# A change to a kernel

A Trainium2 kernel in raw Bass. Each change is traced through the code before it is run; then its result is given, and at the end why.

## The reference

~~~python
import numpy as np
import jax
import jax.numpy as jnp
def _softmax(x, axis=-1):
    return jax.nn.softmax(x, axis=axis)
def _gelu(x):
    return jax.nn.gelu(x, approximate=True)
def _silu(x):
    return jax.nn.silu(x)
def _sigmoid(x):
    return jax.nn.sigmoid(x)
def _layernorm(x, axis=-1, eps=1e-05):
    m = jnp.mean(x, axis=axis, keepdims=True)
    v = jnp.var(x, axis=axis, keepdims=True)
    return (x - m) / jnp.sqrt(v + eps)
def _scatter_add(tgt, idx, src, axis=0):
    return tgt.at[idx].add(src)
def _segment_sum(src, seg, n):
    return jax.ops.segment_sum(src, seg, n)
kernel_name = 'mk_rec_standalone_d1_rec_r8_61f274'
def setup_inputs(seed: int=0):
    np.random.seed(seed)
    _w = jnp.asarray
    def _rec_inputs():
        import jax
        import jax.numpy as jnp
        _rk = jax.random.key(seed)
        r_x_emb = -0.000849101 + 1.0004 * jax.random.normal(jax.random.fold_in(_rk, 1), (512, 39, 16), jnp.float32)
        return r_x_emb
    r_x_emb = _rec_inputs()
    def _L0_rec_setup():
        import jax, jax.numpy as jnp
        import numpy as np
        NUM_FIELD = 39
        CIN_SIZE = [128, 128]
        EMBED_DIM = 16
        BATCH = 256
        key = jax.random.key(seed)
        k1, k2, k3 = jax.random.split(key, 3)
        x_emb = jax.random.normal(k1, (BATCH, NUM_FIELD, EMBED_DIM), dtype=jnp.float32)
        W0 = jax.random.normal(k2, (CIN_SIZE[0], NUM_FIELD * NUM_FIELD), dtype=jnp.float32) * 0.02
        W1 = jax.random.normal(k3, (CIN_SIZE[1], CIN_SIZE[0] * NUM_FIELD), dtype=jnp.float32) * 0.02
        return {'x_emb': x_emb, 'W0': W0, 'W1': W1}
    _L0_rec_all = _L0_rec_setup()
    _L0_rec_in = {k: v for k, v in _L0_rec_all.items() if k in ('W0', 'W1')}
    del _L0_rec_all
    return {'r_x_emb': r_x_emb, 'L0_rec_W0': _L0_rec_in['W0'], 'L0_rec_W1': _L0_rec_in['W1']}
def reference(r_x_emb, L0_rec_W0, L0_rec_W1):
    import jax
    import jax.numpy as jnp
    def _L0_rec_ref(x_emb, W0, W1):
        import jax, jax.numpy as jnp
        import numpy as np
        NUM_FIELD = 39
        CIN_SIZE = [128, 128]
        EMBED_DIM = 16
        BATCH = 256
        B, F, D = x_emb.shape
        x = x_emb
        outs = []
        for W in (W0, W1):
            last = x.shape[1]
            inter = (x[:, :, None, :] * x_emb[:, None, :, :]).reshape(B, last * F, D)
            x = jnp.einsum('bid,hi->bhd', inter, W)
            outs.append(x.sum(axis=-1))
        return jnp.concatenate(outs, axis=-1)
    y = _L0_rec_ref(r_x_emb, L0_rec_W0, L0_rec_W1)
    return y
_drawn_inputs = setup_inputs
def setup_inputs(seed=0):
    import zlib
    import numpy as np
    out = dict(_drawn_inputs(seed))
    spreads = {}
    factors = {}
    for name, (base, spread) in spreads.items():
        noise = np.random.default_rng([zlib.crc32(name.encode()), seed]).standard_normal(out[name].shape)
        drawn = base * np.exp(spread * noise) if base else spread * noise
        out[name] = jnp.asarray(drawn.astype(out[name].dtype))
    for name, factor in factors.items():
        out[name] = (out[name] * factor).astype(out[name].dtype)
    return out
~~~

## The kernel

This version passes the check below. Lines that stand in the diff are not repeated here, as marked.

~~~python
from contextlib import ExitStack
import concourse.bass as bass
import numpy as np
from concourse import mybir
F32 = mybir.dt.float32
F32R = mybir.dt.float32r
ALU = mybir.AluOpType
ACT = mybir.ActivationFunctionType
P = 128
B = 512
F = 39
D = 16
H = 128
COLS = B * D
CW = 512
CHUNKS = COLS // CW
GROUP = P // D
GROUPS = CW // P
FO = F + 1
GW = GROUP * FO
FULL = 6
# ... lines 22 to 32 stand in the diff
SQUARE_ROWS = (0, 32, 64, 96)
def plan_pairs():
    room = {i: FULL * ROW_FIELD.count(i) for i in range(F)}
    owned = {i: [] for i in range(F)}
    def place(pair, seen):
        for i in sorted(set(pair), key=lambda i: len(owned[i]) - room[i]):
            if i in seen:
                continue
            seen.add(i)
            if len(owned[i]) < room[i]:
                owned[i].append(pair)
                return True
            for other in list(owned[i]):
                if other[0] != other[1] and place(other, seen):
                    owned[i].remove(other)
                    owned[i].append(pair)
                    return True
        return False
    for i in range(F):
        for j in range(i + 1, F):
            assert place((i, j), set())
    squares = [i for i in range(F) if not place((i, i), set())]
    assert len(squares) == F * (F + 1) // 2 - FULL * P
    pairs = []
# ... lines 57 to 63 stand in the diff
            return ctx.enter_context(nc.sbuf_tensor(name, shape, dt))
        def ps(name, shape):
# ... lines 66 to 87 stand in the diff
        with nc.sbuf_tensor("z", [P, FULL, CW], F32) as z:
            pass
        z_low = sb("z_low", [P, FULL, CW], F32R)
        x1 = sb("x1", [P, CW])
        x1t_high = sb("x1t_high", [P, CW], F32R)
        x1t_low = sb("x1t_low", [P, CW], F32R)
# ... lines 94 to 107 stand in the diff
        ident_loaded = sem("ident_loaded")
        ones_loaded = sem("ones_loaded")
        w0_loaded = [sem(f"w0_loaded{n}") for n in range(2)]
        w1_loaded = sem("w1_loaded")
        w0_summed = sem("w0_summed")
        weights_high = sem("weights_high")
# ... lines 114 to 121 stand in the diff
        xg_high_done = sem("xg_high_done")
        xg_low_done = sem("xg_low_done")
        blocks_loaded = [sem(f"blocks_loaded{k}") for k in range(2)]
        placed_done = sem("placed_done")
        z_done = sem("z_done")
        squares_done = sem("squares_done")
        high_done = sem("high_done")
        low_a_done = sem("low_a_done")
        low_b_done = sem("low_b_done")
        step_done = sem("step_done")
        x1_out = sem("x1_out")
        last_x1_out = sem("last_x1_out")
        x1_turned = sem("x1_turned")
# ... lines 135 to 163 stand in the diff
        def following(m, k):
            return (m, 1) if k == 0 else (m + 1, 0)
# ... lines 166 to 190 stand in the diff
                if load_next:
                    load_xg(c + 2, k)
                if seen(m, k) == 0:
                    sp.wait_ge(blocks_ones, 1)
                if seen(m, k) >= 2:
                    sp.wait_ge(p_done, GROUPS * (c - 1))
                for b in range(GROUP):
# ... lines 198 to 215 stand in the diff
            sp.dma_start(ident[:, :], identity[:, :]).then_inc(ident_loaded, 16)
# ... lines 217 to 244 stand in the diff
                pool.wait_ge(xg_high_done, c + 1)
                if seen(m, k) >= 2:
                    pool.wait_ge(blocks_loaded[k], 16 * GROUP * m)
                pool.tensor_tensor(xg[:, k, 1], xg_in[:, k], xg[:, k, 0].bitcast(F32), ALU.subtract)\
                    .then_inc(xg_low_done, 1)
            def low(m, k, s):
                c = 2 * m + k
                pool.wait_ge(high_done, STEPS * c + s + 1)
                t = 2 * s + 1
                pool.tensor_tensor(z_low[:, t, :], z[:, t, :], z_high[:, t, :].bitcast(F32), ALU.subtract)\
                    .then_inc(low_b_done, 1)
            def chunk(m, k, split_next=True, more=True):
                c = 2 * m + k
                pool.wait_ge(x_low_done, min(c + 2, CHUNKS) if isinstance(c, int) else c + 2)
                low(m, k, 1)
                split_xg(m, k)
                low(m, k, 2)
                pool.wait_ge(high_done, STEPS * c + STEPS)
                pool.wait_ge(low_b_done, STEPS * c + STEPS - 1)
                lower = z_high[64:P, TILES - 1, :]
                pool.tensor_tensor(lower, squares[64:P, :], lower.bitcast(F32), ALU.subtract)\
                    .then_inc(low_b_done, 1)
                if more:
                    pool.wait_ge(low_b_done, STEPS * c + STEPS)
                    low(*following(m, k), 0)
                if split_next:
                    pool.wait_ge(low_b_done, STEPS * c + STEPS + 1)
                    split_x(m + 1, k)
            pool.memset(blocks[:, :, :, :, :].bitcast(F32), 0.0).then_inc(blocks_zero, 1)
            low(0, 0, 0)
            pool.wait_ge(blocks_zero, 1)
            pool.wait_ge(low_b_done, 1)
            pool.wait_ge(x_low_done, 1)
            split_x(0, 1)
            chunk(0, 0)
            chunk(0, 1)
            with pool.Fori(1, END) as m:
                chunk(m, 0)
                chunk(m, 1)
            chunk(END, 0, split_next=False)
            chunk(END, 1, split_next=False, more=False)
        @block.scalar
# ... lines 287 to 296 stand in the diff
                if seen(m, k) >= 2:
                    act.wait_ge(blocks_loaded[k], 16 * GROUP * m)
                act.activation(xg[:, k, 0], xg_in[:, k], ACT.Copy).then_inc(xg_high_done, 1)
            def high(m, k, s):
                c = 2 * m + k
                act.wait_ge(z_done, 3 * c + s + 1)
                tiles = slice(2 * s, 2 * s + 2)
                act.activation(z_high[:, tiles, :], z[:, tiles, :], ACT.Copy)\
# ... lines 305 to 317 stand in the diff
                if seen(m, k) >= 1:
                    act.wait_ge(x1_turned, c)
                act.activation(x1[:, 0:cols], x1_acc[k][:, 0:cols], ACT.Copy).then_inc(x1_out, 1)
            def turned_to_high(m, k):
                c = 2 * m + k
                act.wait_ge(x1_turned, c + 1)
                if seen(m, k) >= 1:
                    act.wait_ge(p_done, GROUPS * c)
                act.activation(x1t_high[:, :], turned[k][:, :], ACT.Copy).then_inc(turned_high, 1)
            def last_turned_to_high(half):
                act.wait_ge(x1_turned, CHUNKS + half)
                if half == 0:
# ... lines 330 to 381 stand in the diff
            def split_w0(part, tiles):
# ... lines 383 to 394 stand in the diff
            act.activation(blocks[:, :, 0, :, F::FO],
                           ones8[:, :].unsqueeze(1).unsqueeze(1).to_broadcast([P, 2, GROUPS, GROUP]),
# ... lines 397 to 435 stand in the diff
                t = 2 * s
                dve.tensor_tensor(z_low[:, t, :], z[:, t, :], z_high[:, t, :].bitcast(F32), ALU.subtract)\
                    .then_inc(low_a_done, 1)
            def turned_to_low(m, k):
                dve.wait_ge(turned_high, 2 * m + k + 1)
                dve.tensor_tensor(x1t_low[:, :], turned[k][:, :], x1t_high[:, :].bitcast(F32), ALU.subtract)\
                    .then_inc(turned_low, 1)
            def last_turned_to_low(half):
                dve.wait_ge(turned_high, CHUNKS + half)
# ... lines 445 to 497 stand in the diff
                    .then_inc(w0_summed, 1)
            def split_w0(part, tiles):
                dve.wait_ge(weights_high, part + 1)
                dve.tensor_tensor(w0_low[:, tiles, :], w0_in[:, 0, tiles], w0_high[:, tiles, :].bitcast(F32),
                                  ALU.subtract).then_inc(weights_low, 1)
            dve.memset(x1[:, :], 0.0).then_inc(zeros_ready, 1)
            dve.wait_ge(x_high_done, 1)
# ... lines 505 to 543 stand in the diff
                c = 2 * m + k
                if s == 2:
# ... lines 546 to 557 stand in the diff
                c = 2 * m + k
                if s == 0 and seen(m, k) >= 2:
                    pe.wait_ge(turned_low, c - 1)
                pe.wait_ge(low_b_done, STEPS * c + s + 1)
                acc = x1_acc[k][:, :]
                if seen(m, k) == 0 and s <= 1:
                    pe.wait_ge(weights_low, W0_DONE if s else 1)
                if s == STEPS - 1:
                    mm = pe.matmul(acc, w0_high[:, FULL, :], z_high[:, FULL, :], start=False, stop=True)
                else:
                    pe.wait_ge(low_a_done, 3 * c + s + 1)
                    for t in (2 * s, 2 * s + 1):
                        pe.matmul(acc, w0_high[:, t, :], z_high[:, t, :], start=(t == 0), stop=False)
                        pe.matmul(acc, w0_high[:, t, :], z_low[:, t, :], start=False, stop=False)
                        mm = pe.matmul(acc, w0_low[:, t, :], z_high[:, t, :], start=False, stop=False)
                mm.then_inc(step_done, 1)
            def turn_x1(m, k):
                if seen(m, k) == 0:
                    pe.wait_ge(ident_loaded, 16)
                pe.wait_ge(x1_out, 2 * m + k + 1)
                for g in range(GROUPS):
                    at = slice(g * P, (g + 1) * P)
                    mm = pe.transpose(turned[k][:, at], x1[:, at], ident[:, :])
                mm.then_inc(x1_turned, 1)
            def turn_last_x1():
                for half, out_of_acc in enumerate((x1_out, last_x1_out)):
                    pe.wait_ge(out_of_acc, 1 if half else CHUNKS)
                    for g in range(GROUPS // 2):
                        at = (half * GROUPS // 2 + g) * P
                        mm = pe.transpose(last_turned[half][:, g * P:(g + 1) * P], x1[:, at:at + P],
                                          ident[:, :])
                    mm.then_inc(x1_turned, 1)
            def group(m, k, g, acc=None):
                c = 2 * m + k
                if g == 0:
                    pe.wait_ge(turned_low, c + 1)
                    pe.wait_ge(blocks_loaded[k], 16 * GROUP * (m + 1))
# ... lines 595 to 659 stand in the diff
    x, w0, w1 = (np.asarray(a) for a in (r_x_emb, L0_rec_W0, L0_rec_W1))
    pairs, squares = plan_pairs()
    placing = np.zeros((P, TILES - SENT, P), np.float32)
    for p in range(P):
        for t in range(SENT, FULL):
            placing[[pairs[p][t][1], 64 + pairs[p][t][1]], t - SENT, p] = 1
    for at in SQUARE_ROWS:
        for n, i in enumerate(squares):
            placing[[i, 64 + i], FULL - SENT, at + n] = 1
    owner = np.repeat(np.eye(GROUP, dtype=np.float32), D, axis=0)
    w0 = w0.reshape(H, F, F)
    w0_pairs = np.zeros((P, 2, TILES, H), np.float32)
    for p in range(P):
        for t, (i, j) in enumerate(pairs[p]):
            w0_pairs[p, 0, t] = w0[:, i, j]
            if i != j:
                w0_pairs[p, 1, t] = w0[:, j, i]
    for at in SQUARE_ROWS:
# ... lines 678 to 688 stand in the diff
        "owner": owner,
        "w0": w0_pairs,
        "w1": w1.reshape(H, H, F).transpose(1, 2, 0),
    }
    ins = {name: np.ascontiguousarray(a) for name, a in ins.items()}
    nc = bacc.Bacc("TRN2", target_bir_lowering=False, num_devices=1)
    args = [nc.dram_tensor(name, a.shape, F32, kind="ExternalInput").ap() for name, a in ins.items()]
    out = nc.dram_tensor("out_t", (2 * H, B), F32, kind="ExternalOutput").ap()
    build(nc, *args, out)
    r = run_bass_kernel_spmd(nc, [ins], core_ids=[0])
    return np.ascontiguousarray(r.results[0]["out_t"].T)
~~~

## The check

Each version is built for the chip and then run in the instruction-level simulator with its race detector on. The run must end, and the outputs must be finite and agree with the reference within bounds. A version can fail by a data race, a semaphore race, a deadlock, NaN or inf, wrong values, a read of memory that it has not written, or a refusal by the build. The simulator fills memory that was never written with NaN and refuses most reads of bytes that still belong to an earlier tile.

## Change 1, to the kernel above

~~~diff
--- before.py
+++ after.py
@@ -22,11 +22,11 @@
 TILES = FULL + 1
 STEPS = TILES // 2 + 1
 HALF = B // 2
-SENT = 2
-PUTS = STEPS - 1
-HC = CHUNKS // 2
-CB = B // CHUNKS
+SENT = 4
+PUTS = 2
+XW = (1 + SENT) * CW
 WARM = 3
+FIELDS_A_CHUNK = 4
 XS = 3
 ROW_FIELD = (list(range(F)) + list(range(64 - F)) + list(range(F)) + list(range(64 - F, F)))
 ROW_FIELD += list(range(P - len(ROW_FIELD)))
@@ -57,7 +57,7 @@
     for i in ROW_FIELD:
         pairs.append([(i, sum(pair) - i) for pair in (owned[i].pop() for _ in range(FULL))])
     return pairs, squares
-def build(nc, x_rows, x_sent, x_groups, placing, identity, owner, w0, w1, out):
+def build(nc, x_rows, x_groups, placing, identity, owner, w0, w1, out):
     ctx = ExitStack()
     with ctx:
         def sb(name, shape, dt=F32):
@@ -66,22 +66,17 @@
             return ctx.enter_context(nc.psum_tensor(name, shape, F32))
         def sem(name):
             return ctx.enter_context(nc.semaphore(name))
-        with nc.sbuf_tensor("landed", [P, 2 * HC * FO * CB], F32) as landed:
+        with nc.sbuf_tensor("landed", [P, FO * B], F32) as landed:
+            w0_in = landed[:, 0:2 * TILES * H].rearrange("p (a t n) -> p a t n", a=2, n=H)
             place_in = landed[:, 2 * TILES * H:(3 * TILES - SENT) * H].rearrange("p (t n) -> p t n", n=H)
-            w0_in = landed[:, 0:2 * TILES * H].rearrange("p (a t n) -> p a t n", a=2, n=H)
-            w1_in = landed[:, (HC + HC // 2) * FO * CB:(HC + HC // 2) * FO * CB + F * H]\
-                .rearrange("p (j n) -> p j n", n=H)
-        p_high = sb("p_high", [P, HC, FO, CB], F32R)
-        p_low = sb("p_low", [P, HC, FO, CB], F32R)
+        p = sb("p", [P, FO, B])
         w0_high = sb("w0_high", [P, TILES, H], F32R)
         w0_low = sb("w0_low", [P, FULL, H], F32R)
-        w1_high = sb("w1_high", [P, F, H], F32R)
-        w1_low = sb("w1_low", [P, F, H], F32R)
+        w1_in = sb("w1_in", [P, F, H])
         place = sb("place", [P, TILES - SENT, P], F32R)
         ident = sb("ident", [P, P])
         ones8 = sb("ones8", [P, GROUP])
-        x_in = sb("x_in", [P, XS * CW])
-        x_j = sb("x_j", [P, 2, SENT * CW])
+        x_in = sb("x_in", [P, XS * XW])
         x_split = sb("x_split", [P, 2, CW], F32R)
         squares = sb("squares", [P, CW])
         z_high = sb("z_high", [P, TILES, CW], F32R)
@@ -94,14 +89,14 @@
         xg_in = sb("xg_in", [P, 2, GROUPS, F])
         xg = sb("xg", [P, 2, 2, GROUPS, F], F32R)
         blocks = sb("blocks", [P, 2, 2, GROUPS, GW], F32R)
-        sums = sb("sums", [P, 2, HALF])
-        placed = [ps(f"placed{k}", [P, 2 * CW]) for k in range(2)]
+        x2_sum = sb("x2_sum", [P, B])
+        placed = {2: ps("placed2", [P, 2 * CW]), 3: ps("placed3", [P, CW])}
         x1_acc = [ps(f"x1_acc{k}", [P, CW]) for k in range(2)]
         turned = x1_acc
         p_acc = [ps(f"p_acc{k}", [P, CW]) for k in range(2)]
-        out_acc = [p_acc[1][:, 0:HALF], x1_acc[1][:, 0:HALF]]
-        last_turned = [x1_acc[0][:, 0:CW // 2], placed[0][:, CW:CW + CW // 2]]
-        last_acc = [a[:, 0:GW] for a in (*p_acc, *placed)]
+        out_acc = [ps("out_acc0", [P, CW])[:, 0:HALF], x1_acc[1][:, 0:HALF]]
+        last_turned = [x1_acc[0][:, 0:CW // 2], placed[2][:, 0:CW // 2]]
+        last_acc = [a[:, 0:GW] for a in (*p_acc, placed[2][:, CW:], placed[3])]
         zeros_ready = sem("zeros_ready")
         place_loaded = sem("place_loaded")
         place_ready = sem("place_ready")
@@ -114,8 +109,8 @@
         weights_low = sem("weights_low")
         blocks_zero = sem("blocks_zero")
         blocks_ones = sem("blocks_ones")
+        first_loaded = [sem(f"first_loaded{n}") for n in range(2)]
         x_loaded = [sem(f"x_loaded{k}") for k in range(2)]
-        x_j_loaded = [sem(f"x_j_loaded{k}") for k in range(2)]
         xg_loaded = [sem(f"xg_loaded{k}") for k in range(2)]
         x_high_done = sem("x_high_done")
         x_low_done = sem("x_low_done")
@@ -135,29 +130,21 @@
         turned_high = sem("turned_high")
         turned_low = sem("turned_low")
         p_done = sem("p_done")
-        p_high_done = sem("p_high_done")
-        p_low_done = sem("p_low_done")
+        p_out = [sem(f"p_out{n}") for n in range(2)]
         out_done = sem("out_done")
         out_copied = sem("out_copied")
-        x1_sums = sem("x1_sums")
         stored = sem("stored")
         W0_DONE = 4
-        W1_DONE = W0_DONE + HC - 2
         MIDDLE, END = CHUNKS // 4, CHUNKS // 2 - 1
         block = ctx.enter_context(nc.Block())
-        def slot(c):
-            return bass.ds((c % XS) * CW, CW)
-        def p_of(p, c, g):
-            return p[:, bass.ds(c % HC, 1), :, g * GROUP:(g + 1) * GROUP].squeeze(1)
-        def w1_part(m, k):
-            first = (F + 2) // 6
-            return bass.ds((m - 1) * (F // 3) + k * first, F // 3 - first if k else first)
-        def put_count(c, s):
-            return PUTS * c + {2: 1, 1: 2, 3: 3}[s]
+        def x_cols(c, first=0, n=1):
+            return bass.ds((c % XS) * XW + first * CW, n * CW)
+        def batch(c, g):
+            return bass.ds(c * (GROUPS * GROUP) + g * GROUP, GROUP)
+        def p_done_before(c, g):
+            return c * (GROUPS // 2) + g // 2
         def seen(m, k):
             return min(2 * m + k, 2) if isinstance(m, int) else 2
-        def middle(m, k):
-            return isinstance(m, int) and (m, k) == (MIDDLE, 1)
         def last_two(m, k):
             last = ((m, 0) if k == 1 else (m - 1, 1)) if seen(m, k) >= 1 else None
             return last, (m - 1, k) if seen(m, k) >= 2 else None
@@ -166,25 +153,20 @@
         @block.sync
         def _(sp):
             def load_x(c, k):
-                sp.dma_start(x_in[:, slot(c)], x_rows[:, bass.ds(c * CW, CW)]).then_inc(x_loaded[k], 16)
-            def load_x_j(c, k):
-                sp.dma_start(x_j[:, k, :], x_sent[:, c * SENT * CW:(c + 1) * SENT * CW]).then_inc(x_j_loaded[k], 16)
+                sp.dma_start(x_in[:, x_cols(c, 0, 1 + SENT)], x_rows[:, bass.ds(c * XW, XW)])\
+                    .then_inc(x_loaded[k], 16)
             def load_xg(c, k):
                 sp.dma_start(xg_in[:, k], x_groups[:, bass.ds(c * GROUPS, GROUPS), :])\
                     .then_inc(xg_loaded[k], 16)
             def chunk(m, k, load_ahead=True, load_next=True):
                 c = 2 * m + k
-                sent_at, to, at = (c + 2) * SENT * CW, (c + XS) % XS * CW, (c + XS) * CW
+                to, at = (c + XS) % XS * XW, (c + XS) * XW
                 if not isinstance(m, int):
-                    sent_at, to, at = sp.snap(sent_at), sp.snap(to), sp.snap(at)
-                if load_next:
-                    sp.wait_ge(z_done, 3 * c + 1)
-                    sp.dma_start(x_j[:, k, :], x_sent[:, bass.ds(sent_at, SENT * CW)])\
-                        .then_inc(x_j_loaded[k], 16)
+                    to, at = sp.snap(to), sp.snap(at)
                 if load_ahead:
                     sp.wait_ge(z_done, 3 * c + 3)
                     sp.wait_ge(x_loaded[1 - k], 16 * (m + 1 + k))
-                    sp.dma_start(x_in[:, bass.ds(to, CW)], x_rows[:, bass.ds(at, CW)])\
+                    sp.dma_start(x_in[:, bass.ds(to, XW)], x_rows[:, bass.ds(at, XW)])\
                         .then_inc(x_loaded[1 - k], 16)
                 sp.wait_ge(xg_high_done, c + 1)
                 sp.wait_ge(xg_low_done, c + 1)
@@ -198,18 +180,17 @@
                     rows = slice(D * b, D * b + D)
                     sp.dma_start(blocks[rows, k, :, :, FO * b:FO * b + F].bitcast(F32),
                                  xg[rows, k].bitcast(F32)).then_inc(blocks_loaded[k], 16)
-            def store(h):
-                sp.wait_ge(x1_sums, h + 1)
-                sp.dma_start(out[0:H, h * HALF:(h + 1) * HALF], sums[:, 0, :]).then_inc(stored, 16)
-                sp.wait_ge(out_copied, h + 1)
-                sp.dma_start(out[H:2 * H, h * HALF:(h + 1) * HALF], sums[:, 1, :]).then_inc(stored, 16)
-            load_x(0, 0)
-            load_x_j(0, 0)
-            sp.dma_start(w0_in[:, :, 0:SENT], w0[:, :, 0:SENT]).then_inc(w0_loaded[0], 16)
+            def load_w1(fields):
+                sp.dma_start(w1_in[:, fields, :], w1[:, fields, :]).then_inc(w1_loaded, 16)
+            for n, (first, last) in enumerate(((0, 1), (1, 3))):
+                at = slice(first * CW, last * CW)
+                sp.dma_start(x_in[:, at], x_rows[:, at]).then_inc(first_loaded[n], 16)
+            sp.dma_start(w0_in[:, :, 0:2], w0[:, :, 0:2]).then_inc(w0_loaded[0], 16)
+            at = slice(3 * CW, XW)
+            sp.dma_start(x_in[:, at], x_rows[:, at]).then_inc(x_loaded[0], 16)
             sp.dma_start(place_in, placing[:, :, :]).then_inc(place_loaded, 16)
-            sp.dma_start(w0_in[:, :, SENT:], w0[:, :, SENT:]).then_inc(w0_loaded[1], 16)
+            sp.dma_start(w0_in[:, :, 2:], w0[:, :, 2:]).then_inc(w0_loaded[1], 16)
             load_x(1, 1)
-            load_x_j(1, 1)
             for k in range(2):
                 load_xg(k, k)
             sp.dma_start(ones8[:, :], owner[:, :]).then_inc(ones_loaded, 16)
@@ -217,28 +198,30 @@
             sp.wait_ge(x_loaded[0], 16)
             load_x(2, 0)
             chunk(0, 0)
-            sp.dma_start(w1_in, w1[:, :, :]).then_inc(w1_loaded, 16)
+            load_w1(slice(0, F // 2))
             chunk(0, 1)
-            with sp.Fori(1, MIDDLE) as m:
+            load_w1(slice(F // 2, F))
+            with sp.Fori(1, END - 1) as m:
                 chunk(m, 0)
                 chunk(m, 1)
-            chunk(MIDDLE, 0)
-            chunk(MIDDLE, 1)
-            store(0)
-            chunk(END - 2, 0)
-            chunk(END - 2, 1)
             chunk(END - 1, 0)
             chunk(END - 1, 1, load_ahead=False)
             chunk(END, 0, load_ahead=False, load_next=False)
             chunk(END, 1, load_ahead=False, load_next=False)
-            store(1)
-            sp.wait_ge(stored, 4 * 16)
+            for n in range(2):
+                sp.wait_ge(p_out[n], GROUPS // 2 * CHUNKS)
+            sp.dma_start(out[0:H, :], p[:, F, :]).then_inc(stored, 16)
+            for h in range(2):
+                sp.wait_ge(out_copied, h + 1)
+                at = slice(h * HALF, (h + 1) * HALF)
+                sp.dma_start(out[H:2 * H, at], x2_sum[:, at]).then_inc(stored, 16)
+            sp.wait_ge(stored, 3 * 16)
         @block.gpsimd
         def _(pool):
             def split_x(m, k):
                 pool.wait_ge(x_high_done, 2 * m + k + 1)
                 lower = x_split[64:P, k, :]
-                pool.tensor_tensor(lower, x_in[64:P, slot(2 * m + k)], lower.bitcast(F32), ALU.subtract)\
+                pool.tensor_tensor(lower, x_in[64:P, x_cols(2 * m + k)], lower.bitcast(F32), ALU.subtract)\
                     .then_inc(x_low_done, 1)
             def split_xg(m, k):
                 c = 2 * m + k
@@ -287,10 +270,13 @@
         def _(act):
             def split_x(m, k):
                 c = 2 * m + k
-                act.wait_ge(x_loaded[k], 16 * (m + 1))
+                if isinstance(c, int) and c == 0:
+                    act.wait_ge(first_loaded[0], 16)
+                else:
+                    act.wait_ge(x_loaded[k], 16 * (m + 1))
                 if seen(m, k) >= 2:
                     act.wait_ge(placed_done, PUTS * (c - 1))
-                act.activation(x_split[:, k, :], x_in[:, slot(c)], ACT.Copy).then_inc(x_high_done, 1)
+                act.activation(x_split[:, k, :], x_in[:, x_cols(c)], ACT.Copy).then_inc(x_high_done, 1)
             def split_xg(m, k):
                 c = 2 * m + k
                 act.wait_ge(xg_loaded[k], 16 * (m + 1))
@@ -305,13 +291,13 @@
                     .then_inc(high_done, 1)
             def square(m, k):
                 c = 2 * m + k
-                act.wait_ge(placed_done, put_count(c, 3))
+                act.wait_ge(placed_done, PUTS * c + 2)
                 if seen(m, k) >= 1:
                     act.wait_ge(step_done, STEPS * c)
                     act.wait_ge(low_b_done, STEPS * c)
-                act.activation(squares[64:P, :], placed[1][64:P, 0:CW], ACT.Square).then_inc(squares_done, 1)
+                act.activation(squares[64:P, :], placed[3][64:P, :], ACT.Square).then_inc(squares_done, 1)
                 act.wait_ge(squares_done, c + 1)
-                act.activation(z_high[:, TILES - 1, :], placed[1][:, 0:CW], ACT.Square).then_inc(high_done, 1)
+                act.activation(z_high[:, TILES - 1, :], placed[3][:, :], ACT.Square).then_inc(high_done, 1)
             def x1_to_sbuf(m, k, cols=CW):
                 c = 2 * m + k
                 act.wait_ge(step_done, STEPS * (c + 1))
@@ -330,52 +316,33 @@
                     act.wait_ge(p_done, GROUPS * (CHUNKS - 1))
                 at = slice(half * CW // 2, (half + 1) * CW // 2)
                 act.activation(x1t_high[:, at], last_turned[half], ACT.Copy).then_inc(turned_high, 1)
-            def p_to_high(m, k, g, acc=None):
-                c = 2 * m + k
-                acc = p_acc[g % 2][:, 0:GW] if acc is None else acc
+            def p_to_sbuf(m, k, g, acc=None):
+                c = 2 * m + k
+                acc = p_acc[0][:, 0:GW] if acc is None else acc
                 act.wait_ge(p_done, GROUPS * c + g + 1)
-                act.activation(p_of(p_high, c, g), acc.rearrange("p (b j) -> p j b", b=GROUP),
-                               ACT.Copy).then_inc(p_high_done, 1)
-            def split_w1(m, k):
-                act.wait_ge(w1_loaded, 16)
-                at = w1_part(m, k)
-                act.activation(w1_high[:, at, :], w1_in[:, at, :], ACT.Copy).then_inc(weights_high, 1)
+                act.activation(p[:, :, batch(c, g)], acc.rearrange("p (b j) -> p j b", b=GROUP),
+                               ACT.Copy).then_inc(p_out[0], 1)
             def out_to_sbuf(h):
                 act.wait_ge(out_done, h + 1)
-                if h >= 1:
-                    act.wait_ge(stored, 2 * 16 * h)
-                act.activation(sums[:, 1, :], out_acc[h], ACT.Copy).then_inc(out_copied, 1)
-            def chunk(m, k, split_next=True, more=True, w1=False):
+                act.activation(x2_sum[:, h * HALF:(h + 1) * HALF], out_acc[h], ACT.Copy).then_inc(out_copied, 1)
+            def chunk(m, k, split_next=True, more=True):
                 last, before = last_two(m, k)
                 then = following(m, k)
                 split_xg(m, k)
                 if before:
-                    p_to_high(*before, 2)
+                    p_to_sbuf(*before, 2)
                 high(m, k, 2)
-                if before:
-                    p_to_high(*before, 3)
                 if last:
                     turned_to_high(*last)
                 square(m, k)
-                if w1:
-                    split_w1(m, k)
-                if middle(m, k):
+                if seen(m, k) == 1:
+                    act.wait_ge(weights_low, W0_DONE)
+                if last:
+                    p_to_sbuf(*last, 0)
+                if more:
                     high(*then, 0)
+                if split_next:
                     split_x(m + 1, k)
-                    out_to_sbuf(0)
-                    act.wait_ge(x1_sums, 1)
-                    p_to_high(*last, 0)
-                else:
-                    if seen(m, k) == 1:
-                        act.wait_ge(weights_low, W0_DONE)
-                    if last:
-                        p_to_high(*last, 0)
-                    if more:
-                        high(*then, 0)
-                    if split_next:
-                        split_x(m + 1, k)
-                if last:
-                    p_to_high(*last, 1)
                 if more:
                     high(*then, 1)
                 x1_to_sbuf(m, k, CW if more else CW // 2)
@@ -383,12 +350,12 @@
                 act.wait_ge(w0_summed, part + 1)
                 act.activation(w0_high[:, tiles, :], w0_in[:, 0, tiles], ACT.Copy).then_inc(weights_high, 1)
             split_x(0, 0)
+            split_w0(0, slice(0, 2))
+            high(0, 0, 0)
             act.wait_ge(place_loaded, 16)
             act.activation(place[:, :, :], place_in, ACT.Copy).then_inc(place_ready, 1)
-            split_w0(0, slice(0, SENT))
-            high(0, 0, 0)
             high(0, 0, 1)
-            split_w0(1, slice(SENT, TILES))
+            split_w0(1, slice(2, TILES))
             split_x(0, 1)
             act.wait_ge(ones_loaded, 16)
             act.wait_ge(blocks_zero, 1)
@@ -397,39 +364,37 @@
                            ACT.Copy).then_inc(blocks_ones, 1)
             chunk(0, 0)
             chunk(0, 1)
-            with act.Fori(1, MIDDLE) as m:
-                chunk(m, 0, w1=True)
-                chunk(m, 1, w1=True)
-            chunk(MIDDLE, 0)
-            chunk(MIDDLE, 1)
-            with act.Fori(MIDDLE + 1, END) as m:
+            with act.Fori(1, END) as m:
                 chunk(m, 0)
                 chunk(m, 1)
             chunk(END, 0, split_next=False)
             chunk(END, 1, split_next=False, more=False)
-            p_to_high(END, 0, 2)
-            p_to_high(END, 0, 3)
+            p_to_sbuf(END, 0, 2)
             for half in range(2):
                 last_turned_to_high(half)
-            for g in range(GROUPS):
-                p_to_high(END, 1, g, acc=last_acc[g])
+            out_to_sbuf(0)
+            for g in (0, 2):
+                p_to_sbuf(END, 1, g, acc=last_acc[g])
             out_to_sbuf(1)
         @block.vector
         def _(dve):
             def product(m, k, s):
                 c = 2 * m + k
-                if s == 0:
-                    dve.wait_ge(x_loaded[k], 16 * (m + 1))
-                    dve.wait_ge(x_j_loaded[k], 16 * (m + 1))
-                    second = x_j[:, k, :]
+                if s == 2:
+                    dve.wait_ge(placed_done, PUTS * c + 1)
+                    second = placed[2][:, :]
                 else:
-                    dve.wait_ge(placed_done, put_count(c, s))
-                    second = placed[s % 2][:, :]
+                    if isinstance(c, int) and c == 0 and s == 0:
+                        for part in first_loaded:
+                            dve.wait_ge(part, 16)
+                    else:
+                        dve.wait_ge(x_loaded[k], 16 * (m + 1))
+                    second = x_in[:, x_cols(c, 1 + 2 * s, 2)]
                 if seen(m, k) >= 1:
                     dve.wait_ge(step_done, STEPS * (c - 1) + s + 1)
                 dve.tensor_tensor(z[:, 2 * s:2 * s + 2, :],
                                   second.rearrange("p (t n) -> p t n", t=2),
-                                  x_in[:, slot(c)].unsqueeze(1).to_broadcast([P, 2, CW]),
+                                  x_in[:, x_cols(c)].unsqueeze(1).to_broadcast([P, 2, CW]),
                                   ALU.mult).then_inc(z_done, 1)
             def low(m, k, s):
                 dve.wait_ge(high_done, STEPS * (2 * m + k) + s + 1)
@@ -445,53 +410,31 @@
                 at = slice(half * CW // 2, (half + 1) * CW // 2)
                 dve.tensor_tensor(x1t_low[:, at], last_turned[half], x1t_high[:, at].bitcast(F32),
                                   ALU.subtract).then_inc(turned_low, 1)
-            def p_to_low(m, k, g, acc=None):
-                c = 2 * m + k
-                acc = p_acc[g % 2][:, 0:GW] if acc is None else acc
-                dve.wait_ge(p_high_done, GROUPS * c + g + 1)
-                dve.tensor_tensor(p_of(p_low, c, g), acc.rearrange("p (b j) -> p j b", b=GROUP),
-                                  p_of(p_high, c, g).bitcast(F32), ALU.subtract)\
-                    .then_inc(p_low_done, 1)
-            def split_w1(m, k):
-                dve.wait_ge(weights_high, 2 * m + k + 1)
-                at = w1_part(m, k)
-                dve.tensor_tensor(w1_low[:, at, :], w1_in[:, at, :], w1_high[:, at, :].bitcast(F32),
-                                  ALU.subtract).then_inc(weights_low, 1)
-            def sum_x1(h):
-                dve.wait_ge(p_low_done, GROUPS * CHUNKS // 2 * (h + 1))
-                if h >= 1:
-                    dve.wait_ge(stored, 2 * 16 * h)
-                dve.tensor_tensor(sums[:, 0, :], p_high[:, :, F, :].bitcast(F32), p_low[:, :, F, :].bitcast(F32),
-                                  ALU.add).then_inc(x1_sums, 1)
-            def chunk(m, k, more=True, w1=False):
+            def p_to_sbuf(m, k, g, acc=None):
+                c = 2 * m + k
+                acc = p_acc[1][:, 0:GW] if acc is None else acc
+                dve.wait_ge(p_done, GROUPS * c + g + 1)
+                dve.tensor_copy(p[:, :, batch(c, g)], acc.rearrange("p (b j) -> p j b", b=GROUP))\
+                    .then_inc(p_out[1], 1)
+            def chunk(m, k, more=True):
                 last, before = last_two(m, k)
                 then = following(m, k)
-                if w1:
-                    dve.wait_ge(weights_low, W0_DONE + 2 * m + k - 2)
-                elif isinstance(m, int) and (m, k) == (MIDDLE, 0):
-                    dve.wait_ge(weights_low, W1_DONE)
                 product(m, k, 2)
                 low(m, k, 1)
                 if before:
-                    p_to_low(*before, 2)
-                if before:
-                    p_to_low(*before, 3)
+                    p_to_sbuf(*before, 3)
                 if last:
                     turned_to_low(*last)
                 low(m, k, 2)
-                if w1:
-                    split_w1(m, k)
                 if more:
                     product(*then, 0)
-                if middle(m, k):
-                    sum_x1(0)
-                if last:
-                    p_to_low(*last, 0)
                 if more:
                     product(*then, 1)
                     low(*then, 0)
+                if seen(m, k) == 1:
+                    dve.wait_ge(weights_low, W0_DONE)
                 if last:
-                    p_to_low(*last, 1)
+                    p_to_sbuf(*last, 1)
             def sum_w0(part, tiles):
                 dve.wait_ge(w0_loaded[part], 16)
                 dve.tensor_tensor(w0_in[:, 0, tiles], w0_in[:, 0, tiles], w0_in[:, 1, tiles], ALU.add)\
@@ -505,39 +448,32 @@
             lower = x_split[64:P, 0, :]
             dve.tensor_tensor(lower, x_in[64:P, 0:CW], lower.bitcast(F32), ALU.subtract).then_inc(x_low_done, 1)
             product(0, 0, 0)
-            sum_w0(0, slice(0, SENT))
+            sum_w0(0, slice(0, 2))
             product(0, 0, 1)
             low(0, 0, 0)
-            split_w0(0, slice(0, SENT))
-            sum_w0(1, slice(SENT, TILES))
-            split_w0(1, slice(SENT, FULL))
+            split_w0(0, slice(0, 2))
+            sum_w0(1, slice(2, TILES))
+            split_w0(1, slice(2, FULL))
             for at in (SQUARE_ROWS[1], SQUARE_ROWS[3]):
                 part = w0_high[at:at + 32, FULL, :]
                 dve.tensor_tensor(part, w0_in[at:at + 32, 0, FULL], part.bitcast(F32), ALU.subtract)\
                     .then_inc(weights_low, 1)
             chunk(0, 0)
             chunk(0, 1)
-            with dve.Fori(1, MIDDLE) as m:
-                chunk(m, 0, w1=True)
-                chunk(m, 1, w1=True)
-            chunk(MIDDLE, 0)
-            chunk(MIDDLE, 1)
-            with dve.Fori(MIDDLE + 1, END) as m:
+            with dve.Fori(1, END) as m:
                 chunk(m, 0)
                 chunk(m, 1)
             chunk(END, 0)
             chunk(END, 1, more=False)
-            p_to_low(END, 0, 2)
             dve.wait_ge(step_done, STEPS * CHUNKS)
             dve.wait_ge(x1_turned, CHUNKS - 1)
             at = slice(CW // 2, CW)
             dve.tensor_copy(x1[:, at], x1_acc[1][:, at]).then_inc(last_x1_out, 1)
-            p_to_low(END, 0, 3)
+            p_to_sbuf(END, 0, 3)
             for half in range(2):
                 last_turned_to_low(half)
-            for g in range(GROUPS):
-                p_to_low(END, 1, g, acc=last_acc[g])
-            sum_x1(1)
+            for g in (1, 3):
+                p_to_sbuf(END, 1, g, acc=last_acc[g])
         @block.tensor
         def _(pe):
             def put_fields(m, k, s):
@@ -546,12 +482,10 @@
                     pe.wait_ge(x_low_done, c + 1)
                     if seen(m, k) >= 1:
                         pe.wait_ge(z_done, 3 * c)
-                elif s == 1 and seen(m, k) >= 1:
+                elif seen(m, k) >= 1:
                     pe.wait_ge(high_done, STEPS * c)
-                elif s == 3:
-                    pe.wait_ge(z_done, 3 * c + 2)
                 for n, t in enumerate(range(2 * s, min(2 * s + 2, TILES))):
-                    mm = pe.matmul(placed[s % 2][:, n * CW:(n + 1) * CW], place[:, t - SENT, :],
+                    mm = pe.matmul(placed[s][:, n * CW:(n + 1) * CW], place[:, t - SENT, :],
                                    x_split[:, k, :], start=True, stop=True)
                 mm.then_inc(placed_done, 1)
             def layer0(m, k, s):
@@ -595,65 +529,64 @@
                 if acc is None:
                     acc = p_acc[g % 2][:, 0:GW]
                     if g >= 2 or seen(m, k) >= 1:
-                        pe.wait_ge(p_low_done, GROUPS * c + g - 1)
+                        pe.wait_ge(p_out[g % 2], p_done_before(c, g))
                 rows = slice(g * P, (g + 1) * P)
                 x_high, x_low = (blocks[:, k, n, g, :] for n in range(2))
                 pe.matmul(acc, x1t_high[:, rows], x_high, start=True, stop=False)
                 pe.matmul(acc, x1t_high[:, rows], x_low, start=False, stop=False)
                 pe.matmul(acc, x1t_low[:, rows], x_high, start=False, stop=True).then_inc(p_done, 1)
-            def layer1(h):
-                acc = out_acc[h]
-                pe.wait_ge(p_low_done, GROUPS * CHUNKS // 2 * (h + 1))
-                pe.wait_ge(weights_low, W1_DONE)
-                for j in range(F):
-                    pe.matmul(acc, w1_high[:, j, :], p_high[:, :, j, :], start=(j == 0), stop=False)
-                    pe.matmul(acc, w1_high[:, j, :], p_low[:, :, j, :], start=False, stop=False)
-                    mm = pe.matmul(acc, w1_low[:, j, :], p_high[:, :, j, :], start=False, stop=(j == F - 1))
-                mm.then_inc(out_done, 1)
-            def chunk(m, k, ahead=True):
+            def layer1(h, fields):
+                if fields.start == 0:
+                    pe.wait_ge(w1_loaded, 2 * 16)
+                    for n in range(2):
+                        pe.wait_ge(p_out[n], GROUPS // 2 * CHUNKS // 2 * (h + 1))
+                for j in fields:
+                    mm = pe.matmul(out_acc[h], w1_in[:, j, :], p[:, j, h * HALF:(h + 1) * HALF],
+                                   start=(j == 0), stop=(j == F - 1))
+                if fields.stop == F:
+                    mm.then_inc(out_done, 1)
+            def chunk(m, k, ahead=True, fields=None):
                 last, before = last_two(m, k)
                 for s in range(STEPS):
-                    if s == 0:
-                        put_fields(m, k, 3)
-                    elif ahead and s < 3:
-                        put_fields(*following(m, k), 3 - s)
+                    if s in (1, 2) and ahead:
+                        put_fields(*following(m, k), s + 1)
                     layer0(m, k, s)
-                    if middle(m, k) and s == 1:
-                        layer1(0)
-                    if middle(m, k) and s == 2:
-                        pe.wait_ge(out_copied, 1)
                     if s == 0 and before:
                         group(*before, GROUPS - 1)
                     if s == 0 and last:
                         turn_x1(*last)
                     if s >= 1 and last:
                         group(*last, s - 1)
+                if fields:
+                    layer1(0, fields)
             pe.wait_ge(zeros_ready, 1)
             for n in range(WARM):
                 pe.matmul(p_acc[0][:, :], x1[:, 0:P], x1[:, :], start=True, stop=True)
             pe.wait_ge(place_ready, 1)
-            for s in (2, 1):
+            for s in (2, 3):
                 put_fields(0, 0, s)
             chunk(0, 0)
             chunk(0, 1)
             with pe.Fori(1, MIDDLE) as m:
                 chunk(m, 0)
                 chunk(m, 1)
-            chunk(MIDDLE, 0)
-            chunk(MIDDLE, 1)
-            with pe.Fori(MIDDLE + 1, END) as m:
-                chunk(m, 0)
-                chunk(m, 1)
-            chunk(END, 0)
-            chunk(END, 1, ahead=False)
+            at = 0
+            for m in range(MIDDLE, END + 1):
+                for k in range(2):
+                    some = range(at, at + FIELDS_A_CHUNK) if (m, k) != (MIDDLE, 0) else None
+                    at = some.stop if some else at
+                    chunk(m, k, ahead=(m, k) != (END, 1), fields=some)
+            rest = F - at
             group(END, 0, GROUPS - 1)
+            layer1(0, range(at, at + rest // 3))
             turn_last_x1()
+            layer1(0, range(at + rest // 3, F))
             for g in range(GROUPS):
                 pe.wait_ge(turned_low, CHUNKS + g // 2)
                 if g < 2:
-                    pe.wait_ge(p_low_done, GROUPS * (CHUNKS - 1) + g - 1)
+                    pe.wait_ge(p_out[g], p_done_before(CHUNKS - 1, g))
                 group(END, 1, g, acc=last_acc[g])
-            layer1(1)
+            layer1(1, range(F))
 def kernel(r_x_emb, L0_rec_W0, L0_rec_W1):
     import concourse.bacc as bacc
     from concourse.bass_utils import run_bass_kernel_spmd
@@ -678,11 +611,10 @@
         for n, i in enumerate(squares):
             w0_pairs[at + n, 0, FULL] = w0[:, i, i]
     x_fields = x.transpose(1, 0, 2).reshape(F, COLS)
-    second = [[pairs[p][t][1] for t in range(SENT)] for p in range(P)]
+    sources = [ROW_FIELD] + [[pairs[p][t][1] for p in range(P)] for t in range(SENT)]
     ins = {
-        "x_rows": x_fields[ROW_FIELD],
-        "x_sent": x_fields[second].reshape(P, SENT, CHUNKS, CW).transpose(0, 2, 1, 3)
-                                  .reshape(P, CHUNKS * SENT * CW),
+        "x_rows": x_fields[sources].reshape(1 + SENT, P, CHUNKS, CW).transpose(1, 2, 0, 3)
+                                   .reshape(P, CHUNKS * XW),
         "x_groups": x.transpose(0, 2, 1).reshape(B // GROUP, P, F).transpose(1, 0, 2),
         "placing": placing,
         "identity": np.eye(P, dtype=np.float32),
~~~

### Trace

1. The hunks in order.
   - Constants: `SENT` 2→4, `PUTS` 3→2, `XW` = 2560, `FIELDS_A_CHUNK` = 4.
   - SBUF: `landed` is resliced. `p` replaces `p_high`/`p_low`, `w1_in` replaces the split W1, `x_in` becomes `[P, 3*XW]`, `x_j` goes, and `x2_sum` replaces `sums`.
   - PSUM: `placed` is now a dict {2: two banks, 3: one bank}. `out_acc[0]` has its own bank, and `last_turned` and `last_acc` are remapped.
   - Semaphores: `first_loaded[2]` and `p_out[2]` are added; `p_high_done`, `p_low_done`, `x_j_loaded` and `x1_sums` go.
   - Sync: wide x loads, W1 in two loads, stores at the end.
   - Scalar: `p_to_sbuf` for even g; the W1 split goes.
   - Vector: `p_to_sbuf` for odd g; `product` takes s=0,1 from `x_in`; `p_to_low(END, 0, 2)` goes.
   - Tensor: puts for s=2,3 only; `layer1` in fp32 is spread over the late chunks.
   - Host: `x_rows` carries five arrangements.

2. Space. SBUF per partition: W1 −19968, `x_in` +24576, `x_j` −8192, `place` −1024. `p` and `sums` are equal in size to what they replace. The net is a decrease. PSUM: 2+1+2+2+1 = 8 banks, which is exactly full.

3. Does `p` overwrite `landed` too early? `w0_in` takes floats 0..1791 and `place_in` 1792..2175, under fields 0 to 4 of `p`. The first writers are `p_to_sbuf` of chunk 0, in chunk (0,1). Both engines first run `wait_ge(weights_low, W0_DONE)` with 4, and vector makes four increments: two splits and two square rows. Scalar's W0 reads precede `weights_high`, on which those splits wait. The read of `place_in` precedes `place_ready`, then the tensor work, then `p_done`. This is closed by those waits.

4. The x loads. Chunk 0 arrives as columns 0:512 (`first_loaded[0]`), 512:1536 (`first_loaded[1]`) and 1536:2560 (`x_loaded[0]` = 16). `split_x(0,0)` needs only the first. `product(0,0,0)` waits for both first parts, and `product(0,0,1)` waits `x_loaded[0]` 16. `load_x(2, 0)` is issued after sync has seen 16, so no count mixes two loads. Chunk c reloads slot c%3 for c+3 after `z_done` 3c+3; product 2 implies that both halves of `x_split` were read from that slot. For c=0 it waits `x_loaded[1]` ≥ 16, for c=1 `x_loaded[0]` ≥ 32. The last load is c=12 fetching 15, and 16·2560 columns exist. The host layout (P, chunk, 5, 512) matches.

5. The puts. The order is s=2 (tiles 4,5), then s=3 (tile 6), with `place` indices 0,1,2. Product 2 waits `placed_done` 2c+1 and `square` waits 2c+2. Overwriting `placed[2]` waits `z_done` 3c. `placed[3]` waits `high_done` 4c, which is the previous square's second increment. `split_x(c)` waits 2(c−1), both puts of c−2.
   Can the s=3 put inside chunk c lock up? It waits for `square(c)`. Scalar reaches that after `turned_to_high(c-1)`, fed by `turn_x1` at s=0, and after product 2, which needs `placed_done` 2c+1 from the previous chunk. No cycle forms.

6. The `p_out` counts. Scalar takes g=0,2 from `p_acc[0]`, vector g=1,3 from `p_acc[1]`. `p_done_before(c,g)` = 2c+g//2. For c=5, g=2 it is 11, reached by the copy of (5,0); for g=1 it is 10, reached by (4,3). At the end, `last_acc[0]` and `last_acc[1]` wait 30, the fifteenth chunk's second copy. The counters have one incrementing engine each. Batches c·32+g·8 cover 0..511.

7. `layer1(0)`. Chunk 9 starts field 0 after `w1_loaded` 32 and both `p_out` ≥ 16, so chunks 0 to 7 are complete. The copies of group 7 come early in scalar's and vector's chunk 9, so nothing waits in a circle. Seven chunks take 28 fields; rest = 11, giving 28..30 and then 31..38. Only the last part increments `out_done`. `out_acc[0]` is a bank of its own, so other groups' `start` does not clear its bits. The later writes of `p` touch batches 256 and up, other bytes. Both operands are fp32.

8. The tail. The PE runs `group(END,0,3)`, three fields, the transposes, eight fields, the four groups, then `layer1(1)`. Scalar's `out_to_sbuf(0)` sits before its last copies, and the PE needs none of those to finish `layer1(0)`. `turned_low` reaches 15, 16, 17 against waits of 16 and 17. `placed[2]` bank 0 takes the second half of the transposes and bank 1 takes g=2; their last reader, product 2 of chunk 15, precedes `step_done`. `layer1(1)` reuses `x1_acc[1]` after both x1 copies were awaited through `x1_out` and `last_x1_out`. The stores wait `p_out` 32 and each `out_copied`, and `stored` is awaited only at its total of 48.

9. What did the removed `p_to_low(END, 0, 2)` carry? Its `p_high_done` came from scalar's copy after `x1_to_sbuf(END, 1)`, so vector's `tensor_copy(x1[:, at], x1_acc[1][:, at])` followed scalar's read of the same bank. Now both wait only for `step_done` 64 and `x1_turned` 15. Scalar reads columns 0:256 and vector 256:512 of one bank, with nothing between them.
   The bytes are disjoint, both accesses are reads, and the destinations in `x1` are disjoint too. As memory accesses they do not conflict. The Trainium skill's PSUM page says that on silicon two engines reading one bank and quadrant at once raise a collision. Whether the race detector counts a read against a read is not shown. This place stays open.

10. Other pairs of scalar and vector on one bank: `turned_to_low` waits `turned_high`, also for both last halves; the last four groups lie in four banks, each read by one engine. No second such pair appears.

11. Weighing. Values, counts, space and progress all close. The riskiest access is the paired read of `x1_acc[1]` in the tail. No line orders it; it closes only as disjoint reads, if the detector needs a write. The forecast leans to a pass, with a bank conflict there as the main alternative.

Verdict before the run: it passes the check (chance of passing: 60 in 100).

### Result

The version failed with a data race.

~~~text
PsumBankConflict: PSUM bank conflict (core 0): DVE READ(x1_acc1) and the earlier Activation READ(x1_acc1) both use PSUM bank 4, partitions 0-31, and nothing orders them: the earlier instruction is Activation instruction #176 and engine DVE is only synchronized with Activation instructions through #174.
Prior Instruction I-719 : ACT Activation wait:S[x1_turned]>=15 out=[dt.float32@x1_set:[[512, 128], [1, 256]]] in=[dt.float32@x1_acc1_set:[[512, 128], [1, 256]], 0, 1, 0] func=ActivationFunctionType.Copy  update:S[x1_out]++1
Current Instruction I-1028 : DVE TensorCopy wait:S[x1_turned]>=15 out=[dt.float32@x1_set+256:[[512, 128], [1, 256]]] in=[dt.float32@x1_acc1_set+256:[[512, 128], [1, 256]]]  update:S[last_x1_out]++1
~~~

## Trying a fix

Step 9 named this pair: Activation instruction #176 and the DVE `TensorCopy` both read `x1_acc1`, bank 4, and DVE is synchronized only through #174. The detector counts read against read. A repair can make vector await that Activation read; its own increment, `x1_out` reaching `CHUNKS`, supplies this.

~~~diff
--- before.py
+++ after.py
@@ -468,4 +468,5 @@
             dve.wait_ge(step_done, STEPS * CHUNKS)
             dve.wait_ge(x1_turned, CHUNKS - 1)
+            dve.wait_ge(x1_out, CHUNKS)
             at = slice(CW // 2, CW)
             dve.tensor_copy(x1[:, at], x1_acc[1][:, at]).then_inc(last_x1_out, 1)
~~~

Each of the 16 chunks increments `x1_out` once, so 16 is reached only by the scalar read in `x1_to_sbuf(END, 1)`. Scalar needs none of the vector tail to get there, and no later increment exists, so neither a lock-up nor a semaphore race forms. The PE already waits for both x1 copies before the half that needs them. Space is unchanged. The remaining risk is a second fault in the late `layer1` pieces or the tail banks, which the first stop may have hidden. Chance of passing: 88 in 100.

The patched version passed the check.

The run confirms that ordering vector's tail copy behind scalar's last `x1_to_sbuf` ends the conflict; the patched version was not run on a chip. The patch cures the fault and keeps all of the change. It gives up the overlap of the two half copies of `x1`. The two older waits before that copy are now implied by `x1_out` 16. The opposite order, scalar awaiting `last_x1_out` before its half, would also mend it.

## Why change 1 failed

The rule comes from the Trainium skill's PSUM page: two engines may not touch one bank × quadrant at the same time, reads against reads included, whichever columns they take.

Before the change `p_to_low(END, 0, 2)` protected the copy by waiting `p_high_done` 4·14+2+1 = 59. On a chip the shared waits make an overlap likely, and the page measured such reads raising `PSUM_COLLISION` and mostly returning wrong data.

The trace in hindsight. Step 9 found the pair, the removed call and the missing order, then wrote "As memory accesses they do not conflict" and left it open over whether the detector counts reads against reads. Step 11 turned that doubt into a pass: "it closes only as disjoint reads, if the detector needs a write". That was assumed. The PSUM page cited in step 9 already names two reading engines as a collision, and it measured disjoint columns too. The patched version passed with one more wait, so this pair was the only thing that the check held against the change.

Step 7's "copies of group 7" should read the copies of groups 2 and 3 of chunk 7; its counts of 16, 28 and 11 hold. The space sum of step 2 comes to a net −4608 bytes per partition. Step 6 holds on the `p_out` counts, and step 8 on the order of the tail's transposes.

To carry over. When a change deletes or moves a call, list which cross-engine waits that call carried. Then treat accesses by two different engines to one PSUM bank × quadrant as a conflict wherever nothing orders them, even if both only read and their columns are disjoint.
